# Start-up of the weight splitting and the Pool engine's entry into the tile loop in the raw-Bass ViT tower (tokenizer, SSM block, quantised FFN)

A Trainium2 kernel in raw Bass, reviewed for correctness before it was run.

## The reference

~~~python
import numpy as np
import jax
import jax.numpy as jnp
def _softmax(x, axis=-1):
    return jax.nn.softmax(x, axis=axis)
def _gelu(x):
    return jax.nn.gelu(x, approximate=True)
def _silu(x):
    return jax.nn.silu(x)
def _sigmoid(x):
    return jax.nn.sigmoid(x)
def _layernorm(x, axis=-1, eps=1e-05):
    m = jnp.mean(x, axis=axis, keepdims=True)
    v = jnp.var(x, axis=axis, keepdims=True)
    return (x - m) / jnp.sqrt(v + eps)
def _scatter_add(tgt, idx, src, axis=0):
    return tgt.at[idx].add(src)
def _segment_sum(src, seg, n):
    return jax.ops.segment_sum(src, seg, n)
kernel_name = 'mk_vit_tower_d1_tok_img1024_r4_81ce07'
def setup_inputs(seed: int=0):
    np.random.seed(seed)
    _w = jnp.asarray
    def _rec_inputs():
        import jax
        import jax.numpy as jnp
        _rk = jax.random.key(seed)
        x = -0.000125008 + 0.999885 * jax.random.normal(jax.random.fold_in(_rk, 1), (8, 64, 64, 64), jnp.float32)
        return x
    x = _rec_inputs()
    def _L0_tok_setup():
        import jax, jax.numpy as jnp
        import numpy as np
        C_IN = 64
        HIDDEN = 1024
        OUT = 256
        R = 2
        EPS = 1e-05
        def _xavier(key, fan_in, fan_out):
            limit = float(np.sqrt(6.0 / (fan_in + fan_out)))
            return jax.random.uniform(key, (fan_in, fan_out), jnp.float32, -limit, limit)
        def _pixel_unshuffle_tokens(x):
            B, C, H, W = x.shape
            h_pad, w_pad = ((R - H % R) % R, (R - W % R) % R)
            if h_pad or w_pad:
                x = jnp.pad(x, ((0, 0), (0, 0), (0, h_pad), (0, w_pad)))
                H, W = (H + h_pad, W + w_pad)
            Hr, Wr = (H // R, W // R)
            x = x.reshape(B, C, Hr, R, Wr, R)
            x = x.transpose(0, 2, 4, 1, 3, 5)
            return x.reshape(B, Hr * Wr, C * R * R)
        key = jax.random.key(seed)
        kx, k1, k2 = jax.random.split(key, 3)
        shuf = C_IN * R * R
        x = jax.random.normal(kx, (32, C_IN, 64, 64), jnp.float32)
        w1 = _xavier(k1, shuf, HIDDEN)
        b1 = jnp.zeros((HIDDEN,), jnp.float32)
        w2 = _xavier(k2, HIDDEN, OUT)
        b2 = jnp.zeros((OUT,), jnp.float32)
        gamma = jnp.ones((OUT,), jnp.float32)
        beta = jnp.zeros((OUT,), jnp.float32)
        return {'x': x, 'w1': w1, 'b1': b1, 'w2': w2, 'b2': b2, 'gamma': gamma, 'beta': beta}
    _L0_tok_all = _L0_tok_setup()
    _L0_tok_in = {k: v for k, v in _L0_tok_all.items() if k in ('w1', 'b1', 'w2', 'b2', 'gamma', 'beta')}
    del _L0_tok_all
    def _L0_attn_setup():
        import jax, jax.numpy as jnp
        import numpy as np
        from jax import lax
        D_MODEL = 256
        D_STATE = 128
        D_CONV = 4
        EXPAND = 2
        HEADDIM = 64
        D_INNER = EXPAND * D_MODEL
        NHEADS = D_INNER // HEADDIM
        CONV_DIM = D_INNER + 2 * D_STATE
        D_IN_PROJ = 2 * D_INNER + 2 * D_STATE + NHEADS
        EPS = 1e-05
        def _ssm_forward(x, in_proj_w, conv_w, conv_b, norm_w, out_proj_w, dt_bias, A_log, D_param):
            B, L, _ = x.shape
            zxbcdt = jnp.einsum('bld,ed->ble', x, in_proj_w)
            z = zxbcdt[..., :D_INNER]
            xBC = zxbcdt[..., D_INNER:D_INNER + CONV_DIM]
            dt = zxbcdt[..., D_INNER + CONV_DIM:]
            xBC_c = lax.conv_general_dilated(xBC.transpose(0, 2, 1), conv_w, window_strides=(1,), padding=[(D_CONV - 1, 0)], feature_group_count=CONV_DIM, dimension_numbers=('NCH', 'OIH', 'NCH'))
            xBC = jax.nn.silu((xBC_c + conv_b[None, :, None]).transpose(0, 2, 1))
            x_part = xBC[..., :D_INNER]
            B_part = xBC[..., D_INNER:D_INNER + D_STATE]
            C_part = xBC[..., D_INNER + D_STATE:]
            x_heads = x_part.reshape(B, L, NHEADS, HEADDIM)
            dt = jax.nn.softplus(dt + dt_bias)
            A = -jnp.exp(A_log)
            def step(state, inp):
                x_t, B_t, C_t, dt_t = inp
                decay = jnp.exp(A[None, :] * dt_t)
                state = state * decay[:, :, None, None] + (x_t * dt_t[:, :, None])[..., None] * B_t[:, None, None, :]
                y_t = jnp.einsum('bhpn,bn->bhp', state, C_t)
                return (state, y_t)
            state0 = jnp.zeros((B, NHEADS, HEADDIM, D_STATE), dtype=x.dtype)
            inputs = (jnp.moveaxis(x_heads, 1, 0), jnp.moveaxis(B_part, 1, 0), jnp.moveaxis(C_part, 1, 0), jnp.moveaxis(dt, 1, 0))
            _, y_seq = lax.scan(step, state0, inputs)
            y = jnp.moveaxis(y_seq, 0, 1).reshape(B, L, D_INNER)
            D_full = jnp.repeat(D_param, HEADDIM)
            y = y + x_part * D_full
            y = y * jax.nn.silu(z)
            y = y * jax.lax.rsqrt(jnp.mean(y * y, axis=-1, keepdims=True) + EPS) * norm_w
            return jnp.einsum('ble,de->bld', y, out_proj_w)
        key = jax.random.key(seed)
        ks = jax.random.split(key, 8)
        B, L = (2, 512)
        x = jax.random.normal(ks[0], (B, L, D_MODEL), dtype=jnp.float32)
        in_proj_w = jax.random.normal(ks[1], (D_IN_PROJ, D_MODEL), dtype=jnp.float32) * 0.02
        conv_w = jax.random.normal(ks[2], (CONV_DIM, 1, D_CONV), dtype=jnp.float32) * 0.2
        conv_b = jax.random.normal(ks[3], (CONV_DIM,), dtype=jnp.float32) * 0.02
        norm_w = jnp.ones((D_INNER,), dtype=jnp.float32)
        out_proj_w = jax.random.normal(ks[4], (D_MODEL, D_INNER), dtype=jnp.float32) * 0.02
        dt_bias = jax.random.normal(ks[5], (NHEADS,), dtype=jnp.float32) * 0.1
        A_log = jax.random.normal(ks[6], (NHEADS,), dtype=jnp.float32) * 0.1
        D_param = jnp.ones((NHEADS,), dtype=jnp.float32)
        return {'x': x, 'in_proj_w': in_proj_w, 'conv_w': conv_w, 'conv_b': conv_b, 'norm_w': norm_w, 'out_proj_w': out_proj_w, 'dt_bias': dt_bias, 'A_log': A_log, 'D_param': D_param}
    _L0_attn_all = _L0_attn_setup()
    _L0_attn_in = {k: v for k, v in _L0_attn_all.items() if k in ('in_proj_w', 'conv_w', 'conv_b', 'norm_w', 'out_proj_w', 'dt_bias', 'A_log', 'D_param')}
    del _L0_attn_all
    def _L0_ffn_setup():
        import jax, jax.numpy as jnp
        import numpy as np
        B, S, H, F, G = (8, 512, 256, 1024, 128)
        EPS = 1e-05
        def _dequant(q, scales, g):
            K, N = q.shape
            w = (q.astype(jnp.float32) - 128.0).reshape(K // g, g, N) * scales[:, None, :]
            return w.reshape(K, N)
        key = jax.random.key(seed)
        ks = jax.random.split(key, 8)
        x = jax.random.normal(ks[0], (B, S, H), dtype=jnp.float32)
        ln_gamma = jnp.ones((H,), jnp.float32)
        ln_beta = jnp.zeros((H,), jnp.float32)
        fc1_q = jax.random.randint(ks[1], (H, F), 0, 64, dtype=jnp.int32)
        fc2_q = jax.random.randint(ks[2], (F, H), 0, 64, dtype=jnp.int32)
        fc1_scales = jax.random.uniform(ks[3], (H // G, F), jnp.float32) * 0.02 + 0.001
        fc2_scales = jax.random.uniform(ks[4], (F // G, H), jnp.float32) * 0.02 + 0.001
        fc1_bias = jax.random.normal(ks[5], (F,), jnp.float32) * 0.02
        fc2_bias = jax.random.normal(ks[6], (H,), jnp.float32) * 0.02
        return {'x': x, 'ln_gamma': ln_gamma, 'ln_beta': ln_beta, 'fc1_q': fc1_q, 'fc1_scales': fc1_scales, 'fc1_bias': fc1_bias, 'fc2_q': fc2_q, 'fc2_scales': fc2_scales, 'fc2_bias': fc2_bias}
    _L0_ffn_all = _L0_ffn_setup()
    _L0_ffn_in = {k: v for k, v in _L0_ffn_all.items() if k in ('ln_gamma', 'ln_beta', 'fc1_q', 'fc1_scales', 'fc1_bias', 'fc2_q', 'fc2_scales', 'fc2_bias')}
    del _L0_ffn_all
    return {'x': x, 'L0_tok_w1': _L0_tok_in['w1'], 'L0_tok_b1': _L0_tok_in['b1'], 'L0_tok_w2': _L0_tok_in['w2'], 'L0_tok_b2': _L0_tok_in['b2'], 'L0_tok_gamma': _L0_tok_in['gamma'], 'L0_tok_beta': _L0_tok_in['beta'], 'L0_attn_in_proj_w': _L0_attn_in['in_proj_w'], 'L0_attn_conv_w': _L0_attn_in['conv_w'], 'L0_attn_conv_b': _L0_attn_in['conv_b'], 'L0_attn_norm_w': _L0_attn_in['norm_w'], 'L0_attn_out_proj_w': _L0_attn_in['out_proj_w'], 'L0_attn_dt_bias': _L0_attn_in['dt_bias'], 'L0_attn_A_log': _L0_attn_in['A_log'], 'L0_attn_D_param': _L0_attn_in['D_param'], 'L0_ffn_ln_gamma': _L0_ffn_in['ln_gamma'], 'L0_ffn_ln_beta': _L0_ffn_in['ln_beta'], 'L0_ffn_fc1_q': _L0_ffn_in['fc1_q'], 'L0_ffn_fc1_scales': _L0_ffn_in['fc1_scales'], 'L0_ffn_fc1_bias': _L0_ffn_in['fc1_bias'], 'L0_ffn_fc2_q': _L0_ffn_in['fc2_q'], 'L0_ffn_fc2_scales': _L0_ffn_in['fc2_scales'], 'L0_ffn_fc2_bias': _L0_ffn_in['fc2_bias']}
def reference(x, L0_tok_w1, L0_tok_b1, L0_tok_w2, L0_tok_b2, L0_tok_gamma, L0_tok_beta, L0_attn_in_proj_w, L0_attn_conv_w, L0_attn_conv_b, L0_attn_norm_w, L0_attn_out_proj_w, L0_attn_dt_bias, L0_attn_A_log, L0_attn_D_param, L0_ffn_ln_gamma, L0_ffn_ln_beta, L0_ffn_fc1_q, L0_ffn_fc1_scales, L0_ffn_fc1_bias, L0_ffn_fc2_q, L0_ffn_fc2_scales, L0_ffn_fc2_bias):
    import jax
    import jax.numpy as jnp
    def _L0_tok_ref(x, w1, b1, w2, b2, gamma, beta):
        import jax, jax.numpy as jnp
        import numpy as np
        C_IN = 64
        HIDDEN = 1024
        OUT = 256
        R = 2
        EPS = 1e-05
        def _xavier(key, fan_in, fan_out):
            limit = float(np.sqrt(6.0 / (fan_in + fan_out)))
            return jax.random.uniform(key, (fan_in, fan_out), jnp.float32, -limit, limit)
        def _pixel_unshuffle_tokens(x):
            B, C, H, W = x.shape
            h_pad, w_pad = ((R - H % R) % R, (R - W % R) % R)
            if h_pad or w_pad:
                x = jnp.pad(x, ((0, 0), (0, 0), (0, h_pad), (0, w_pad)))
                H, W = (H + h_pad, W + w_pad)
            Hr, Wr = (H // R, W // R)
            x = x.reshape(B, C, Hr, R, Wr, R)
            x = x.transpose(0, 2, 4, 1, 3, 5)
            return x.reshape(B, Hr * Wr, C * R * R)
        t = _pixel_unshuffle_tokens(x)
        h = jax.nn.gelu(jnp.einsum('btc,ch->bth', t, w1) + b1, approximate=False)
        y = jnp.einsum('bth,ho->bto', h, w2) + b2
        mu = jnp.mean(y, axis=-1, keepdims=True)
        var = jnp.mean(jnp.square(y - mu), axis=-1, keepdims=True)
        return (y - mu) * jax.lax.rsqrt(var + EPS) * gamma + beta
    def _L0_attn_ref(x, in_proj_w, conv_w, conv_b, norm_w, out_proj_w, dt_bias, A_log, D_param):
        import jax, jax.numpy as jnp
        import numpy as np
        from jax import lax
        D_MODEL = 256
        D_STATE = 128
        D_CONV = 4
        EXPAND = 2
        HEADDIM = 64
        D_INNER = EXPAND * D_MODEL
        NHEADS = D_INNER // HEADDIM
        CONV_DIM = D_INNER + 2 * D_STATE
        D_IN_PROJ = 2 * D_INNER + 2 * D_STATE + NHEADS
        EPS = 1e-05
        def _ssm_forward(x, in_proj_w, conv_w, conv_b, norm_w, out_proj_w, dt_bias, A_log, D_param):
            B, L, _ = x.shape
            zxbcdt = jnp.einsum('bld,ed->ble', x, in_proj_w)
            z = zxbcdt[..., :D_INNER]
            xBC = zxbcdt[..., D_INNER:D_INNER + CONV_DIM]
            dt = zxbcdt[..., D_INNER + CONV_DIM:]
            xBC_c = lax.conv_general_dilated(xBC.transpose(0, 2, 1), conv_w, window_strides=(1,), padding=[(D_CONV - 1, 0)], feature_group_count=CONV_DIM, dimension_numbers=('NCH', 'OIH', 'NCH'))
            xBC = jax.nn.silu((xBC_c + conv_b[None, :, None]).transpose(0, 2, 1))
            x_part = xBC[..., :D_INNER]
            B_part = xBC[..., D_INNER:D_INNER + D_STATE]
            C_part = xBC[..., D_INNER + D_STATE:]
            x_heads = x_part.reshape(B, L, NHEADS, HEADDIM)
            dt = jax.nn.softplus(dt + dt_bias)
            A = -jnp.exp(A_log)
            def step(state, inp):
                x_t, B_t, C_t, dt_t = inp
                decay = jnp.exp(A[None, :] * dt_t)
                state = state * decay[:, :, None, None] + (x_t * dt_t[:, :, None])[..., None] * B_t[:, None, None, :]
                y_t = jnp.einsum('bhpn,bn->bhp', state, C_t)
                return (state, y_t)
            state0 = jnp.zeros((B, NHEADS, HEADDIM, D_STATE), dtype=x.dtype)
            inputs = (jnp.moveaxis(x_heads, 1, 0), jnp.moveaxis(B_part, 1, 0), jnp.moveaxis(C_part, 1, 0), jnp.moveaxis(dt, 1, 0))
            _, y_seq = lax.scan(step, state0, inputs)
            y = jnp.moveaxis(y_seq, 0, 1).reshape(B, L, D_INNER)
            D_full = jnp.repeat(D_param, HEADDIM)
            y = y + x_part * D_full
            y = y * jax.nn.silu(z)
            y = y * jax.lax.rsqrt(jnp.mean(y * y, axis=-1, keepdims=True) + EPS) * norm_w
            return jnp.einsum('ble,de->bld', y, out_proj_w)
        return _ssm_forward(x, in_proj_w, conv_w, conv_b, norm_w, out_proj_w, dt_bias, A_log, D_param)
    def _L0_ffn_ref(x, ln_gamma, ln_beta, fc1_q, fc1_scales, fc1_bias, fc2_q, fc2_scales, fc2_bias):
        import jax, jax.numpy as jnp
        import numpy as np
        B, S, H, F, G = (8, 512, 256, 1024, 128)
        EPS = 1e-05
        def _dequant(q, scales, g):
            K, N = q.shape
            w = (q.astype(jnp.float32) - 128.0).reshape(K // g, g, N) * scales[:, None, :]
            return w.reshape(K, N)
        residual = x
        mu = jnp.mean(x, axis=-1, keepdims=True)
        var = jnp.mean(jnp.square(x - mu), axis=-1, keepdims=True)
        h = (x - mu) * jax.lax.rsqrt(var + EPS) * ln_gamma + ln_beta
        hf = h.reshape(-1, H)
        w1 = _dequant(fc1_q, fc1_scales, G)
        y = hf @ w1 + fc1_bias
        y = jax.nn.silu(y)
        w2 = _dequant(fc2_q, fc2_scales, G)
        z = y @ w2 + fc2_bias
        return residual + 0.5 * z.reshape(residual.shape)
    h = _L0_tok_ref(x, L0_tok_w1, L0_tok_b1, L0_tok_w2, L0_tok_b2, L0_tok_gamma, L0_tok_beta)
    h = h + _L0_attn_ref(_layernorm(h, axis=-1), L0_attn_in_proj_w, L0_attn_conv_w, L0_attn_conv_b, L0_attn_norm_w, L0_attn_out_proj_w, L0_attn_dt_bias, L0_attn_A_log, L0_attn_D_param)
    h = h + _L0_ffn_ref(_layernorm(h, axis=-1), L0_ffn_ln_gamma, L0_ffn_ln_beta, L0_ffn_fc1_q, L0_ffn_fc1_scales, L0_ffn_fc1_bias, L0_ffn_fc2_q, L0_ffn_fc2_scales, L0_ffn_fc2_bias)
    return h
_drawn_inputs = setup_inputs
def setup_inputs(seed=0):
    import zlib
    import numpy as np
    out = dict(_drawn_inputs(seed))
    spreads = {'L0_tok_b1': (0.0, 0.1),
     'L0_tok_b2': (0.0, 0.1),
     'L0_tok_gamma': (1.0, 0.2),
     'L0_tok_beta': (0.0, 0.1),
     'L0_attn_norm_w': (1.0, 0.2),
     'L0_attn_D_param': (1.0, 0.2),
     'L0_ffn_ln_gamma': (1.0, 0.2),
     'L0_ffn_ln_beta': (0.0, 0.1)}
    factors = {'L0_attn_dt_bias': 64.0,
     'L0_attn_A_log': 64.0,
     'L0_ffn_fc1_bias': 64.0,
     'L0_ffn_fc2_bias': 64.0}
    for name, (base, spread) in spreads.items():
        noise = np.random.default_rng([zlib.crc32(name.encode()), seed]).standard_normal(out[name].shape)
        drawn = base * np.exp(spread * noise) if base else spread * noise
        out[name] = jnp.asarray(drawn.astype(out[name].dtype))
    for name, factor in factors.items():
        out[name] = (out[name] * factor).astype(out[name].dtype)
    return out
~~~

## The kernel before

This version deadlocked:

~~~text
DeadlockException: Deadlock detected!
simulate(): machine quiescent with 30 timeline(s) still parked — deadlock:
  core 0 I-10749: parked on SemWait { wait: SyncWait { sync_type: semaphore, id: 132, ant_name: Some("tok_hi"), wait_mode: sem_ge_imm, wait_value: Some(1), wait_reg: None }, receive_overhead_ns: 7 }
  core 0 I-10751: parked on DeviceAcquire { device: Engine { engine: DVE, component: WAIT_STAGE }, role: OTHER, parts: DeviceParts { mask: 65535, mode: 0 } }
  core 0 I-10753: parked on DeviceAcquire { device: Engine { engine: DVE, component: WAIT_STAGE }, role: OTHER, parts: DeviceParts { mask: 65535, mode: 0 } }
  core 0 I-10755: parked on DeviceAcquire { device: Engine { engine: DVE, component: WAIT_STAGE }, role: OTHER, parts: DeviceParts { mask: 65535, mode: 0 } }
  core 0 I-10757: parked on DeviceAcquire { device: Engine { engine: DVE, component: WAIT_STAGE }, role: OTHER, parts: DeviceParts { mask: 65535, mode: 0 } }
  core 0 I-10759: parked on DeviceAcquire { device: Engine { engine: DVE, component: WAIT_STAGE }, role: OTHER, parts: DeviceParts { mask: 65535, mode: 0 } }
  core 0 I-10761: parked on DeviceAcquire { device: Engine { engine: DVE, component: WAIT_STAGE }, role: OTHER, parts: DeviceParts { mask: 65535, mode: 0 } }
  core 0 I-10763: parked on DeviceAcquire { device: Engine { engine: DVE, component: WAIT_STAGE }, role: OTHER, parts: DeviceParts { mask: 65535, mode: 0 } }
[cut]
~~~

Parts that the change does not touch are left out, as marked.

~~~python
from contextlib import ExitStack
import concourse.bass as bass
from concourse import mybir
ALU = mybir.AluOpType
ACT = mybir.ActivationFunctionType
F32 = mybir.dt.float32
F32R = mybir.dt.float32r
I32 = mybir.dt.int32
P = 128
EPS = 1e-5
class Count:
    def __init__(self, loop, per, extra):
        self.loop, self.per, self.extra = loop, per, extra
    def __add__(self, n):
        return Count(self.loop, self.per, self.extra + n)
    def __sub__(self, n):
        return Count(self.loop, self.per, self.extra - n)
    def __mul__(self, n):
        return Count(self.loop, self.per * n, self.extra * n)
    __radd__, __rmul__ = __add__, __mul__
class Loop:
    def __init__(self, eng, image, registers):
# ... lines 23 to 32 left out
def vit_tower(nc, x, tok_w1, tok_b1, tok_w2, tok_b2, tok_gamma, tok_beta, in_proj_w, conv_w, conv_b,
              norm_w, out_proj_w, dt_bias, A_log, D_param, ln_gamma, ln_beta, fc1_q, fc1_scales,
              fc1_bias, fc2_q, fc2_scales, fc2_bias, out):
    B, CIN, HH, WW = x.shape
    HR, WR = HH // 2, WW // 2
    L = HR * WR
    HID = tok_w1.shape[1]
    DM = tok_w2.shape[1]
    NH = dt_bias.shape[0]
    DI = out_proj_w.shape[1]
    HD = DI // NH
    NS = (conv_w.shape[0] - DI) // 2
    TAPS = conv_w.shape[2]
    HALO = TAPS - 1
    E_ALL = in_proj_w.shape[0]
    T = 2 * P
    TILES = B * L // T
    PER_B = L // T
    ROWS = T // WR
    NT = HID // P
    KM = DM // P
    KI = DI // P
    NCV = conv_w.shape[0] // P
    RING = 4
    assert CIN * 4 == 2 * P and KM == 2 and NS == P and PER_B == 4 and fc1_q.shape[1] == HID
    ctx = ExitStack()
    with ctx:
        def sb(name, shape, dt=F32):
            return ctx.enter_context(nc.sbuf_tensor(name, shape, dt))
        def sem(name):
            return ctx.enter_context(nc.semaphore(name))
# ... lines 64 to 119 left out
        S = sb("S", [P, DI])
# ... lines 121 to 137 left out
        def bank(name):
            return ctx.enter_context(nc.psum_tensor(name, [P, 512], F32))
# ... lines 140 to 158 left out
        w_hi = sem("w_hi")
        w_lo = sem("w_lo")
        beta_product = sem("beta_product")
        fcb_ready = sem("fcb_ready")
# ... lines 163 to 268 left out
        LOADS = []
# ... lines 270 to 272 left out
        HALF = NT // 2
        def parts(kind, i):
# ... lines 275 to 285 left out
            return [[w[:, 2 * i:2 * i + 2, :].rearrange("p k n -> p (k n)") for w in f2]]
        FIRST_PART, n_parts = [], 0
        for kind, i in LOADS:
            FIRST_PART.append(n_parts)
            n_parts += len(parts(kind, i))
        FIRST_PART.append(n_parts)
        IN_FC = [n for n, (kind, _) in enumerate(LOADS) if kind in ("f1", "f2")]
        TURNED = [n for n, (kind, _) in enumerate(LOADS) if kind in ("win", "wout")]
# ... lines 294 to 298 left out
        FC_SLOTS = 3
# ... lines 300 to 325 left out
        TOK_CONSTS = [
# ... lines 327 to 331 left out
        CONSTS = [
# ... lines 333 to 348 left out
        def _(sp):
# ... lines 350 to 378 left out
            def load_fc(o):
                n, slot = IN_FC[o], o % FC_SLOTS
                kind, i = LOADS[n]
                if o >= FC_SLOTS:
                    sp.wait_ge(w_lo, FIRST_PART[n - FC_SLOTS + 1])
                    if o - FC_SLOTS < 4:
                        sp.wait_ge(beta_product, o - FC_SLOTS + 1)
# ... lines 386 to 393 left out
                    sp.dma_start(sdst.rearrange("p (k n) -> p k n", n=DM),
                                 fc2_scales[2 * i:2 * (i + 1), :].partition_broadcast(P)).then_inc(scale_loaded[slot], 16)
            load_x(0, 0)
            for n, (kind, i) in enumerate(LOADS[:IN_FC[0]]):
                dst, s = stage[n], w_loaded[n]
                if kind == "w1":
                    for a in range(2):
                        sp.dma_start(dst[a * CIN:(a + 1) * CIN, :], W1ROWS[a, :, i, :]).then_inc(s, 16)
                elif kind == "w2":
                    sp.dma_start(dst.rearrange("p (k n) -> p k n", n=DM),
                                 tok_w2[i * HALF * P:(i + 1) * HALF * P, :].rearrange("(k p) n -> p k n", p=P)).then_inc(s, 16)
                elif kind == "win":
                    rows = min(4 * P, E_ALL - i * 4 * P)
                    full = rows // P
                    sp.dma_start(dst[:, 0:full * DM].rearrange("p (k n) -> p k n", n=DM),
                                 in_proj_w[i * 4 * P:(i * 4 + full) * P, :].rearrange("(k p) n -> p k n", p=P)).then_inc(s, 16)
                    if rows % P:
                        sp.dma_start(dst[0:NH, full * DM:(full + 1) * DM], in_proj_w[E_ALL - NH:E_ALL, :]).then_inc(s, 16)
                else:
                    sp.dma_start(dst.rearrange("p (k n) -> p k n", n=DI),
                                 out_proj_w.rearrange("(k p) n -> p k n", p=P)).then_inc(s, 16)
                if n == 3:
                    for dst, src in TOK_CONSTS:
                        sp.dma_start(dst, src, allow_slow_non_contiguous=True).then_inc(tok_const_loaded, 16)
                if n == 6:
                    for dst, src in CONSTS:
                        sp.dma_start(dst, src, allow_slow_non_contiguous=True).then_inc(const_loaded, 16)
                if n == 7:
                    load_x(1, 1)
            load_x(2, 2)
            sp.wait_ge(w_lo, FIRST_PART[4])
            for o in range(FC_SLOTS):
                load_fc(o)
            steps(sp, step)
            for c in range(2):
                sp.wait_ge(out_stored[c], at(16 * TILES))
        @block.gpsimd
        def _(pool):
            pool.memset(ident[:, :], 0.0).then_inc(ident_ready, 1)
            pool.memset(ident4[:, :, :], 0.0).then_inc(ident_ready, 1)
            pool.memset(notfirst[:, :], 1.0).then_inc(ident_ready, 1)
            pool.memset(zeros[:, :], 0.0).then_inc(ident_ready, 1)
            pool.memset(S[:, :], 0.0).then_inc(ident_ready, 1)
            pool.memset(mhalf[:, :], -0.5).then_inc(ident_ready, 1)
            pool.wait_ge(ident_ready, 6)
            pool.affine_select(out=ident[:, :], in_=ident[:, :], compare_op=ALU.not_equal, fill=1.0, base=0,
                               pattern=[[-1, P]], channel_multiplier=1).then_inc(ident_ready, 1)
            pool.affine_select(out=ident4[:, :, :], in_=ident4[:, :, :], compare_op=ALU.not_equal, fill=1.0,
                               base=0, pattern=[[0, 4], [-1, P]], channel_multiplier=1).then_inc(ident_ready, 1)
            pool.affine_select(out=notfirst[:, :], in_=notfirst[:, :], compare_op=ALU.not_equal, fill=0.0,
                               base=0, pattern=[[0, 1]], channel_multiplier=1).then_inc(ident_ready, 1)
            def scale_x(k, q, c):
                g, par = 2 * k + c, q % 2
                pool.wait_ge(xtm_done, at(g + 1))
                wait(pool, yintra_done, g)
                pool.tensor_tensor(heads(xdt[:, :]), heads(xtm[:, :]), per_head(dtt[:, par, c, :]),
                                   ALU.mult).then_inc(xdt_done, 1)
            def skip_x(k, c):
                g = 2 * k + c
                pool.wait_ge(xdt_done, at(g + 1))
                pool.tensor_tensor(heads(xtm[:, :]), heads(xtm[:, :]), per_head(dpar[:, :]),
                                   ALU.mult).then_inc(xd_done, 1)
            def decay_x(k, c):
                g = 2 * k + c
                pool.wait_ge(xdt_done, at(g + 1))
                pool.wait_ge(dlast_done, at(2 * g + 2))
                wait(pool, ds_done, g)
                pool.tensor_tensor(heads(xw[:, :]), heads(xdt[:, :]), per_head(dlast[:, :]),
                                   ALU.mult).then_inc(xw_done, 1)
            def decay_state(k, q, c):
                g, par = 2 * k + c, q % 2
                pool.wait_ge(yinter_done, at(g + 1))
                pool.wait_ge(pp_done, at(k + 1))
                wait(pool, s_done, g)
                pool.tensor_tensor(heads(S[:, :]), heads(S[:, :]), per_head(pp[:, par, 1, c, :]),
                                   ALU.mult).then_inc(s_decayed, 1)
            def split_x(j, q):
                pool.wait_ge(xs_hi, at(j + 1))
                pool.tensor_tensor(xs[1][:, :, :], xin[q % 2][:, :].rearrange("p (t b) -> p b t", b=2),
                                   xs[0][:, :, :], ALU.subtract).then_inc(xs_lo, 1)
            def add_skip(k, c):
                g = 2 * k + c
                pool.wait_ge(ya_done, at(g + 1))
                pool.wait_ge(xd_done, at(g + 1))
                pool.tensor_tensor(yb[:, c, :], yb[:, c, :], xtm[:, :], ALU.add).then_inc(skip_added, 1)
            def inverse_rms(k, c):
                g = 2 * k + c
                pool.wait_ge(msq_done, at(g + 1))
                pool.tensor_tensor(yr[:, c:c + 1], msq[:, c:c + 1], mhalf[:, :], ALU.pow).then_inc(yr_done, 1)
            def inverse_std(which, c, stats, stats_count, powers):
                pool.wait_ge(stats, at(stats_count))
                pool.tensor_tensor(rstd[:, which, c:c + 1], veps[:, which, c:c + 1], mhalf[:, :],
                                   ALU.pow).then_inc(powers, 1)
            def std_y(j, c):
                inverse_std(0, c, y_stats, 5 * (2 * j + c) + 4, pow_y)
            def std_h1(j, c):
                inverse_std(1, c, h1_stats, 3 * (2 * j + c) + 3, pow_h1)
            def std_h2(k, c):
                inverse_std(2, c, h2_stats, 4 * (2 * k + c) + 4, pow_h2)
            def std_x3(k, c):
                inverse_std(3, c, x3_stats, 3 * (2 * k + c) + 3, pow_x3)
            def residual(k, q, c):
                g, par = 2 * k + c, q % 2
                pool.wait_ge(x3_done, at(g + 1))
                wait(pool, out_ready, g - 3)
                pool.tensor_tensor(res[:, par, c, :], h2[:, c, :], x3[:, c, :], ALU.add).then_inc(res_steps, 1)
                pool.wait_ge(res_steps, at(2 * g + 1))
                pool.tensor_tensor(res[:, par, c, :], res[:, par, c, :], fb2[:, :], ALU.add).then_inc(res_steps, 1)
            def halo(j, q):
                wait(pool, taps, 3 * NCV * j)
                passed(pool)
                if q % PER_B == 0:
                    pool.memset(raw[:, :, 0:HALO], 0.0).then_inc(halo_ready, 1)
                else:
                    pool.tensor_copy(raw[:, :, 0:HALO], raw[:, :, T:T + HALO]).then_inc(halo_ready, 1)
            def step(k, q):
                j = k + 1
                if k == 0:
                    pool.wait_ge(const_loaded, 16 * len(CONSTS))
                if has_scan(k):
                    scale_x(k, q, 0)
                    skip_x(k, 0)
                    decay_x(k, 0)
                    add_skip(k, 0)
                    decay_state(k, q, 0)
                if has_next(k):
                    halo(j, q + 1)
                    std_y(j, 0)
                if has_scan(k):
                    inverse_rms(k, 0)
                if has_next(k):
                    std_h1(j, 0)
                    std_y(j, 1)
                if has_scan(k):
                    scale_x(k, q, 1)
                    std_h2(k, 0)
                if has_next(k):
                    std_h1(j, 1)
                if known(k, lambda m: m + 2 < TILES):
                    split_x(k + 2, q + 2)
                if has_scan(k):
                    decay_x(k, 1)
                    skip_x(k, 1)
                    std_x3(k, 0)
                    add_skip(k, 1)
                    decay_state(k, q, 1)
                    inverse_rms(k, 1)
                    if k == 0:
                        pool.wait_ge(dequant, len(IN_FC))
                        pool.wait_ge(const_ready, 1)
                    residual(k, q, 0)
                    std_h2(k, 1)
                    std_x3(k, 1)
                    residual(k, q, 1)
            split_x(0, 0)
            steps(pool, step)
        @block.scalar
        def _(act):
            def split_load(n):
                kind, i = LOADS[n]
                for p, (hi, lo) in enumerate(parts(kind, i)):
                    if n in TURNED:
                        act.wait_ge(w_turned, TURNED.index(n) + 1)
                    elif n in IN_FC:
                        act.wait_ge(dequant, IN_FC.index(n) + 1)
                    else:
                        act.wait_ge(*load_count(n))
                    if kind == "wout" and p >= 2:
                        act.wait_ge(w_lo, FIRST_PART[n] + p - 1)
                    act.activation(hi, part_source(n, p), ACT.Copy, scale=part_scale(n, p)).then_inc(w_hi, 1)
            def split_x(j, q):
                act.wait_ge(x_loaded[q % 2], at(32 * count_pairs(j, q)))
                wait(act, tok1_done, NT * j)
                act.activation(xs[0][:, :, :], xin[q % 2][:, :].rearrange("p (t b) -> p b t", b=2),
                               ACT.Copy).then_inc(xs_hi, 1)
            def x_and_b(k, c):
                g = 2 * k + c
                act.wait_ge(xT_done, at(g + 1))
                wait(act, skip_added, g)
                act.activation(xtm[:, :], trb[:, :], ACT.Copy).then_inc(xtm_done, 1)
                act.wait_ge(bT_done, at(g + 1))
                wait(act, ds_done, g)
                act.activation(btm[:, :], yib[:, 0:NS], ACT.Copy).then_inc(btm_done, 1)
            def y_turned(k, c):
                g = 2 * k + c
                act.wait_ge(yT_done, at(g + 1))
                wait(act, outp_done, g)
                act.activation(yT[0][:, :, :], trb[:, :].rearrange("p (k t) -> p k t", t=P),
                               ACT.Copy).then_inc(yT_hi, 1)
            def square(k, c):
                g = 2 * k + c
                act.wait_ge(gated, at(g + 1))
                wait(act, sq_done, g)
                wait(act, msq_done, g - 1)
                act.activation(sq[:, :], yb[:, c, :], ACT.Square, accum_out=ssum[:, c:c + 1]).then_inc(sq_done, 1)
            def hidden(i, func, bias, done, full, full_done, hi_done, lo_done, hid_free, between):
                for n in range(NT + 1):
                    if n < NT:
                        act.wait_ge(done, at(NT * i + n + 1))
                        wait(act, lo_done, NT * i + n + 1 - RING)
                        act.activation(full[:, n % RING, :], wide[n % 2][:, 0:T], func,
                                       bias=bias[:, n:n + 1]).then_inc(full_done, 1)
                    if n >= 1:
                        if n == 1:
                            wait(act, *hid_free)
                        act.wait_ge(full_done, at(NT * i + n))
                        act.activation(hid[0][:, n - 1, :], full[:, (n - 1) % RING, :], ACT.Copy).then_inc(hi_done, 1)
                    between(n)
            def step(k, q):
                j, i = k + 1, k - 1
                def in_tok1(n):
                    if k == -1 and n in (3, 6):
                        split_load(1 + n // 3)
                    if has_scan(k) and n == 1:
                        x_and_b(k, 0)
                    if n == NT - 1:
                        act.preload_act_table_set("silu_and_others")
                if k == -1:
                    act.wait_ge(tok_const_loaded, 16 * len(TOK_CONSTS))
                if has_next(k):
                    hidden(j, ACT.Gelu, b1c, tok1_done, hfull, gelu_done, tok_hi, tok_lo,
                           (fc2_done, 2 * (j - 2)), in_tok1)
                else:
                    for n in range(NT):
                        in_tok1(n)
                if has_scan(k):
                    square(k, 0)
                    y_turned(k, 0)
                if has_prev(k):
                    act.wait_ge(fT_done, at(i + 1))
                    wait(act, fc1_done, NT * i)
                    act.activation(fT[0][:, :, :], yxb[:, :].rearrange("p (k t) -> p k t", t=T),
                                   ACT.Copy).then_inc(fT_hi, 1)
                if has_scan(k):
                    x_and_b(k, 1)
                if k == -1:
                    for n in TURNED:
                        if n == TURNED[-1]:
                            act.wait_ge(const_loaded, 16 * len(CONSTS))
                        split_load(n)
                if known(k, lambda i: i + 2 < TILES):
                    split_x(k + 2, q + 2)
                if k == 0:
                    for n in IN_FC:
                        split_load(n)
                if has_prev(k):
                    hidden(i, ACT.Silu, fcb, fc1_done, ffull, silu_done, fc_hi, fc_lo,
                           (tok2_done, 2 * j + 2) if has_next(k) else (fc2_done, 2 * i), lambda n: None)
                if has_next(k):
                    act.wait_ge(uT_done, at(j + 1))
                    wait(act, dt_done, j)
                    act.activation(uT[0][:, :, :], trb[:, :].rearrange("p (k t) -> p k t", t=T),
                                   ACT.Copy).then_inc(uT_hi, 1)
                if has_scan(k):
                    square(k, 1)
                if has_scan(k) and not has_next(k):
                    y_turned(k, 1)
                if has_next(k):
                    act.wait_ge(halo_ready, at(j + 1))
                    for n in range(NCV):
                        m = NCV * j + n
                        act.wait_ge(xbc_done, at(m + 1))
                        act.activation(raw[:, n, HALO:HALO + T], wide[n % 2][:, 0:T], ACT.Copy).then_inc(raw_done, 1)
                        wait(act, xc_done, m - 2)
                        act.activation(acc[:, n % 3, :], wide[n % 2][:, 0:T], ACT.Identity,
                                       scale=cw[:, n, HALO:TAPS], bias=cb[:, n:n + 1]).then_inc(tap0_done, 1)
                        if n == 0 and has_scan(k):
                            y_turned(k, 1)
                        if n >= 2:
                            conv_silu(k, j, n - 2)
                    for c in range(2):
                        act.wait_ge(z_done, at(2 * j + c + 1))
                        wait(act, gated, 2 * j - 1 + c)
                        act.activation(sz[:, c, :], wide[c][:, :], ACT.Silu).then_inc(sz_done, 1)
                    for n in range(NCV - 2, NCV):
                        conv_silu(k, j, n)
                    act.preload_act_table_set("natural_log_exp_and_others")
                    if k == -1:
                        act.activation(expa[:, :, :], alog[:, :, :], ACT.Exp).then_inc(expa_ready, 1)
                    act.wait_ge(dt_vec, at(4 * j + 1))
                    act.activation(dab[:, :, :], dtr[:, :, :], ACT.Abs).then_inc(dt_act, 1)
                    act.wait_ge(dt_act, at(4 * j + 1))
                    act.activation(dex[:, :, :], dab[:, :, :], ACT.Exp, scale=-1.0).then_inc(dt_act, 1)
                    act.wait_ge(dt_act, at(4 * j + 2))
                    act.activation(dln[:, :, :], dex[:, :, :], ACT.Ln, bias=1.0).then_inc(dt_act, 1)
                    act.wait_ge(dt_vec, at(4 * j + 3))
                    wait(act, decT_done, j)
                    act.activation(dec[:, :, :], da[:, :, :], ACT.Exp, scale=-1.0).then_inc(dt_act, 1)
                    act.preload_act_table_set("gelu_and_others")
            def conv_silu(k, j, n):
                act.wait_ge(taps, at(3 * (NCV * j + n - n % 2) + 2 * HALO - 1 + n % 2))
                if n == 0:
                    wait(act, xT_done, 2 * j)
                    wait(act, bT_done, 2 * j)
                    wait(act, yinter_done, 2 * j)
                act.activation(xc[:, n, :], acc[:, n % 3, :], ACT.Silu).then_inc(xc_done, 1)
            def count_pairs(j, q):
                return j // 2 + 1 if isinstance(j, int) else Count(j.loop, j.per // 2, j.extra // 2 + 1)
            split_load(0)
            split_load(1)
            split_x(0, 0)
            steps(act, step)
        @block.tensor
        def _(pe):
            def product(dst, pairs):
                n = len(pairs)
                for m, (lhs, rhs) in enumerate(pairs):
                    pe.matmul(dst, lhs[0], rhs[0], start=(m == 0), stop=False)
                    pe.matmul(dst, lhs[0], rhs[1], start=False, stop=False)
                    last = pe.matmul(dst, lhs[1], rhs[0], start=False, stop=(m == n - 1))
                return last
            def turn_load(n):
# ... lines 706 to 708 left out
                if TURNED.index(n) >= 2:
                    pe.wait_ge(w_lo, FIRST_PART[n - 1])
                if kind == "win":
                    rows = min(4 * P, E_ALL - i * 4 * P)
# ... lines 713 to 838 left out
            def step(k, q):
# ... lines 840 to 862 left out
                if k == -1:
                    turn_load(TURNED[0])
                    pe.wait_ge(w_lo, FIRST_PART[4])
                if has_next(k):
                    if has_scan(k):
# ... lines 868 to 891 left out
                if k == 1:
                    pe.wait_ge(w_lo, FIRST_PART[-1])
                if has_prev(k):
                    pe.wait_ge(fT_lo, at(i + 1))
# ... lines 896 to 927 left out
                if has_next(k):
                    if k == -1:
                        pe.wait_ge(w_lo, FIRST_PART[7])
                    pe.wait_ge(uT_lo, at(j + 1))
                    channels(k, j, 0)
# ... lines 933 to 938 left out
                if has_next(k):
                    channels(k, j, 1)
                    if k == -1:
                        pe.wait_ge(w_lo, FIRST_PART[8])
                    wait(pe, scan_done, 4 * j)
                    for c in range(2):
# ... lines 945 to 969 left out
            pe.wait_ge(ident_ready, 9)
            pe.wait_ge(w_lo, FIRST_PART[2])
            steps(pe, step)
        @block.vector
        def _(dve):
            def dequantise(n):
# ... lines 976 to 978 left out
                dve.scalar_tensor_tensor(out=stage[n], in0=stage[n].bitcast(I32), scalar=-128.0,
                                         in1=scale_stage[o % FC_SLOTS], op0=ALU.add, op1=ALU.mult).then_inc(dequant, 1)
            def split_load(n):
                kind, i = LOADS[n]
                for p, (hi, lo) in enumerate(parts(kind, i)):
                    dve.wait_ge(w_hi, FIRST_PART[n] + p + 1)
                    dve.scalar_tensor_tensor(out=lo, in0=part_source(n, p), scalar=part_scale(n, p), in1=hi,
                                             op0=ALU.mult, op1=ALU.subtract).then_inc(w_lo, 1)
            def fc1_bias_sum():
                dve.wait_ge(beta_product, 4)
# ... lines 989 to 1110 left out
            def step(k, q):
                j, i = k + 1, k - 1
                for n in range(NT):
# ... lines 1114 to 1123 left out
                        if n == 2:
                            multiply_up(k)
                        if n == 4:
                            scan(k, 0, 1)
                            keep_last(k, 0, 1)
                        if n == 5:
                            mask(k, 0, 1)
                        if n == 6:
                            keep_products(k, q)
                    if has_prev(k) and n == 3:
                        norm_f(i, 1)
                    if k == -1 and n in (3, 6):
                        split_load(1 + n // 3)
                if k == -1:
                    split_load(TURNED[0])
                    dve.wait_ge(tok_const_loaded, 16 * len(TOK_CONSTS))
                if has_scan(k):
                    own_part(k, 0)
                    gate(k, 0)
                    state(k, q, 0)
                if has_next(k):
                    make_y(j, 0)
                    moments(rows_y(j, 0))
                    centre_y(j, 0)
                if k == -1:
                    split_load(TURNED[1])
                if has_scan(k):
                    mean_square(k, 0)
                    y_lo(k, 0)
                if has_prev(k):
                    dve.wait_ge(fT_hi, at(i + 1))
                    dve.tensor_tensor(fT[1][:, :, :], yxb[:, :].rearrange("p (k t) -> p k t", t=T), fT[0][:, :, :],
                                      ALU.subtract).then_inc(fT_lo, 1)
                if has_next(k):
                    make_h1(j, q + 1, 0)
                    make_y(j, 1)
                    moments(rows_h1(j, q + 1, 0), rows_y(j, 1))
                    centre_y(j, 1)
                if k == -1:
                    split_load(TURNED[2])
                if has_scan(k):
                    scan(k, 1, 0)
                    keep_last(k, 1, 0)
                if has_next(k):
                    make_h1(j, q + 1, 1)
                if has_scan(k):
                    mask(k, 1, 0)
                    make_h2(k, q, 0)
                rows = []
                if has_next(k):
                    rows.append(rows_h1(j, q + 1, 1))
                if has_scan(k):
                    rows.append(rows_h2(k, 0))
                moments(*rows)
                if k == -1:
                    dve.wait_ge(const_loaded, 16 * len(CONSTS))
                    split_load(TURNED[3])
                if k == 0:
                    dve.tensor_scalar(fb2[:, :], fb2[:, :], 0.5, None, ALU.mult).then_inc(const_ready, 1)
                    dequantise(IN_FC[0])
                for n in range(NT):
                    if has_scan(k) and n == NT - 1:
                        from_state(k, q, 1)
                    if has_prev(k):
                        hidden_lo(i, n, ffull, fc_hi, fc_lo)
                    if has_next(k) and n in (1, 4):
                        norm_u(j, q + 1, n // 4)
                    if has_scan(k) and n == 2:
                        scan(k, 1, 1)
                        keep_last(k, 1, 1)
                    if has_scan(k) and n == 3:
                        mask(k, 1, 1)
                    if k == 0 and n == 4:
                        for m in IN_FC:
                            if m + 1 in IN_FC:
                                dequantise(m + 1)
                            split_load(m)
                        fc1_bias_sum()
                    if has_scan(k) and n == 5:
                        make_x3(k, 0)
                        moments(rows_x3(k, 0))
                if has_scan(k):
                    own_part(k, 1)
                if has_next(k):
                    dve.wait_ge(uT_hi, at(j + 1))
                    dve.tensor_tensor(uT[1][:, :, :], trb[:, :].rearrange("p (k t) -> p k t", t=T), uT[0][:, :, :],
                                      ALU.subtract).then_inc(uT_lo, 1)
                if has_scan(k):
                    gate(k, 1)
                    state(k, q, 1)
                if has_prev(k):
                    output(i, q - 1, 0)
                if has_scan(k):
                    norm_f(k, 0)
                    mean_square(k, 1)
                    y_lo(k, 1)
                if has_next(k):
                    convolve(j, 0)
                    step_bias(j)
                    convolve(j, 2)
                if has_scan(k):
                    make_h2(k, q, 1)
                    moments(rows_h2(k, 1))
                if has_next(k):
                    convolve(j, 4)
                if has_scan(k):
                    make_x3(k, 1)
                    moments(rows_x3(k, 1))
                if has_next(k):
                    time_steps(j, q + 1)
                if has_prev(k):
                    output(i, q - 1, 1)
            def output(i, q, c):
                dve.wait_ge(fc2_done, at(2 * i + c + 1))
                dve.wait_ge(res_steps, at(4 * i + 2 * c + 2))
                wait(dve, out_stored[c], 16 * i)
                dve.tensor_tensor(ob[:, c, :], tmb[:, 0:DM], res[:, q % 2, c, :], ALU.add).then_inc(out_ready, 1)
            def convolve(j, n):
                seq = 3 * (NCV * j + n)
                for t in range(1, TAPS):
                    for m in (n, n + 1):
                        if t == 1:
                            dve.wait_ge(tap0_done, at(NCV * j + m + 1))
                            dve.wait_ge(raw_done, at(NCV * j + m + 1))
                        else:
                            dve.wait_ge(taps, at(seq + 2 * (t - 2) + (m - n) + 1))
                        o = HALO - t
                        dve.scalar_tensor_tensor(out=acc[:, m % 3, :], in0=raw[:, m, o:o + T],
                                                 scalar=cw[:, m, HALO - t:HALO - t + 1], in1=acc[:, m % 3, :],
                                                 op0=ALU.mult, op1=ALU.add).then_inc(taps, 1)
            def step_bias(j):
                dve.wait_ge(dt_done, at(j + 1))
                dve.tensor_tensor(dtr[:, :, :], bcb[:, 0:2 * NH].rearrange("p (c h) -> p c h", c=2), dtb[:, :, :],
                                  ALU.add).then_inc(dt_vec, 1)
            def time_steps(j, q):
                par = q % 2
                dve.wait_ge(dt_vec, at(4 * j + 1))
                dve.wait_ge(dt_act, at(4 * j + 3))
                dve.scalar_tensor_tensor(out=dtt[:, par, :, :], in0=dtr[:, :, :], scalar=0.0, in1=dln[:, :, :],
                                         op0=ALU.max, op1=ALU.add).then_inc(dt_vec, 1)
                if j == 0:
                    dve.wait_ge(expa_ready, 1)
                dve.wait_ge(dt_vec, at(4 * j + 2))
                dve.tensor_tensor(da[:, :, :], dtt[:, par, :, :], expa[:, :, :], ALU.mult).then_inc(dt_vec, 1)
                dve.wait_ge(dt_act, at(4 * j + 4))
                dve.tensor_scalar(decz[:, par, :, :], dec[:, :, :], notfirst[:, 0:1], None,
                                  ALU.mult).then_inc(dt_vec, 1)
            def multiply_up(k):
                dve.wait_ge(decT_done, at(k + 1))
                dve.tensor_tensor_scan(pT[:, :], tmb[0:2 * NH, 0:P], zeros[0:2 * NH, :], 1.0, ALU.mult,
                                       ALU.add).then_inc(pT_done, 1)
            def keep_products(k, q):
                dve.wait_ge(ppT_done, at(k + 1))
                dve.tensor_copy(pp[:, q % 2, :, :, :].rearrange("p a c h -> p (a c h)"),
                                tmb[:, P:P + 4 * NH]).then_inc(pp_done, 1)
            steps(dve, step)
_INS = ['x', 'L0_tok_w1', 'L0_tok_b1', 'L0_tok_w2', 'L0_tok_b2', 'L0_tok_gamma', 'L0_tok_beta',
        'L0_attn_in_proj_w', 'L0_attn_conv_w', 'L0_attn_conv_b', 'L0_attn_norm_w', 'L0_attn_out_proj_w',
        'L0_attn_dt_bias', 'L0_attn_A_log', 'L0_attn_D_param', 'L0_ffn_ln_gamma', 'L0_ffn_ln_beta',
        'L0_ffn_fc1_q', 'L0_ffn_fc1_scales', 'L0_ffn_fc1_bias', 'L0_ffn_fc2_q', 'L0_ffn_fc2_scales',
        'L0_ffn_fc2_bias']
_OUTS = [((8, 1024, 256), 'float32')]
def kernel(**inputs):
    import numpy as _np
    import concourse.bacc as _bacc
    from concourse import mybir as _mybir
    from concourse.bass_utils import run_bass_kernel_spmd as _run
    nc = _bacc.Bacc("TRN2", target_bir_lowering=False, num_devices=1)
    arrays, args = {}, []
    for name in _INS:
        a = _np.ascontiguousarray(inputs[name])
        arrays[f"in_{name}_dram"] = a
        args.append(nc.dram_tensor(f"in_{name}_dram", a.shape, _mybir.dt.from_np(a.dtype), kind="ExternalInput").ap())
    for i, (shape, dtype) in enumerate(_OUTS):
        dt = _mybir.dt.from_np(_np.dtype(dtype))
        args.append(nc.dram_tensor(f"out_{i}_dram", shape, dt, kind="ExternalOutput").ap())
    vit_tower(nc, *args)
    r = _run(nc, [arrays], core_ids=[0])
    got = tuple(r.results[0][f"out_{i}_dram"] for i in range(len(_OUTS)))
    return got[0]
~~~

## The change

Each weight is kept as a rounded high part written by ScalarE and a residual low part written by VectorE, and TensorE multiplies both. The change has VectorE produce the low parts of the first two loads before it enters its steps, so that `w_lo` reaches the count TensorE waits for. It also has the Pool engine wait until the first staged load has been split before it starts its own steps, where it begins to write working buffers.

~~~diff
--- before.py
+++ after.py
@@ -545,8 +545,9 @@
                     std_h2(k, 1)
                     std_x3(k, 1)
                     residual(k, q, 1)
             split_x(0, 0)
+            pool.wait_ge(w_lo, FIRST_PART[1])
             steps(pool, step)
         @block.scalar
         def _(act):
             def split_load(n):
@@ -1275,8 +1276,10 @@
             def keep_products(k, q):
                 dve.wait_ge(ppT_done, at(k + 1))
                 dve.tensor_copy(pp[:, q % 2, :, :, :].rearrange("p a c h -> p (a c h)"),
                                 tmb[:, P:P + 4 * NH]).then_inc(pp_done, 1)
+            split_load(0)
+            split_load(1)
             steps(dve, step)
 _INS = ['x', 'L0_tok_w1', 'L0_tok_b1', 'L0_tok_w2', 'L0_tok_b2', 'L0_tok_gamma', 'L0_tok_beta',
         'L0_attn_in_proj_w', 'L0_attn_conv_w', 'L0_attn_conv_b', 'L0_attn_norm_w', 'L0_attn_out_proj_w',
         'L0_attn_dt_bias', 'L0_attn_A_log', 'L0_attn_D_param', 'L0_ffn_ln_gamma', 'L0_ffn_ln_beta',
~~~

## The check

The check is the build for the chip, then a run in the instruction-level simulator with its race detector on. The run must end, and the outputs must be finite and agree with the reference within bounds. The ways it can end:

A. it passes
B. a data race: two accesses to the same memory (SBUF, PSUM or DRAM) that nothing orders, a PSUM bank conflict among them
C. a semaphore race: a wait that different increments can meet, or an increment or clear that is not ordered with a wait and can change what the wait sees
D. deadlock or hang: instructions wait on each other for ever, whether the build finds the cycle, the simulator stops, or the run times out
E. NaN or inf turns up in an output or on the way
F. wrong values: finite, but they differ from the reference by more than the check allows
G. a read of memory that was never written or still holds another tile's data, or an access out of bounds
H. the build refuses the kernel: no space, an operand or instruction that the hardware rules do not allow, or a check of the builder such as low-precision accumulation
I. the chip stops the program with an error

## The review, before the run

**The old deadlock.** TensorE's prologue has `pe.wait_ge(w_lo, FIRST_PART[2])`. In the old version, VectorE's first `split_load` in the visible code was `split_load(1 + n // 3)` with n = 3, that is load 2. It came after a wait on `tok_hi`, which needs TensorE's first product. Loads 0 and 1 never got a low part, which matches VectorE parked on `tok_hi` >= 1. The two new calls supply exactly `FIRST_PART[2]` increments.

**Order of parts on both engines.** ScalarE issues loads 0 and 1, then 2 and 3 at n = 3 and 6, then TURNED, then IN_FC. VectorE now follows the same order. Its wait `FIRST_PART[n] + p + 1` on `w_hi` therefore names the right part. Only VectorE's `split_load` is seen to increment `w_lo`, so no other increment can meet a wait early.

**New cycles.**
- VectorE's prologue waits only for `w_hi`. ScalarE's first two splits wait only for their DMAs, and SP issues these with no wait on VectorE.
- Pool runs `split_x(0, 0)` before its new wait, so `xs_lo` is not held back. The nine `ident_ready` increments come earlier still.
- At k = -1, n = 3, ScalarE reaches `split_load(2)` after gelu 3, which needs no `tok_lo` (3 + 1 - RING = 0). Gelu 4 needs `tok_lo` = 1, and VectorE gives that before its own n = 3.
- SP's `sp.wait_ge(w_lo, FIRST_PART[4])` is met by loads 2 and 3 inside that same loop.

**Pool against the staging memory.** At k = -1 Pool's first write is `pool.memset(raw[:, :, 0:HALO], 0.0)`, and `wait(pool, taps, 3 * NCV * j)` gives nothing at j = 0. If stage 0 lies over `raw`, the new wait orders ScalarE's and VectorE's reads before the memset, since `w_lo` follows `w_hi`. The count covers load 0 only. It would be too small if `raw`'s halo columns also touched another stage. The stage allocation is not shown, but three FC slots guarded by `FIRST_PART[4]` suggest that some of loads 1 to 3 share the FC slots and load 0 sits elsewhere. This place deserves the least trust.

**DMA to VectorE.** VectorE does not wait on `w_loaded`. The order runs through ScalarE's wait and its `w_hi` increment, as for loads 2 and 3.

**Pool's `split_x`.** `xs[1]` is rewritten only after `xs_hi`. ScalarE gives that after `wait(act, tok1_done, NT * j)`, so TensorE has finished the previous tile. `xin` reuse depends on `load_x`, which is not shown. Pool's order `std_h1`, `split_x(k + 2)`, `decay_x` closes no loop: ScalarE's matching split needs `add_skip(k, 0)`, which Pool has already issued.

**Pool's own chains.** `skip_x` and `decay_x` wait on `xdt_done`, and the second half of `residual` waits on `res_steps` 2g + 1. The Trainium skill's "GPSIMD Engine Reference" says program order does not synchronise the Q7 cores with each other. These chains work on equal partitions and carry explicit waits as well.

**FFN start.** `residual` at k = 0 waits for `dequant` = len(IN_FC). VectorE gives the last of these at n = 4, before its `make_x3` at n = 5, which Pool's `std_x3` needs earlier in the same step.

**Shapes and numerics.** The new calls reuse a helper already used for loads 2 and 3. `xin - xs[0]` uses the same "p (t b) -> p b t" view as the high part. The split adds no new approximation. Large positive `dt_bias` and `A_log` drive `exp(-da)` to zero.

**What remains.** The old run stopped before the first tile product, so that run tested nothing later. The unseen allocation and TensorE code could still hold a missing order. No visible line supports a concrete failure.

Chances: A 0.69, B 0.13, C 0.02, D 0.06, E 0.01, F 0.04, G 0.03, H 0.01, I 0.01.

Forecast: A

## The result

The version passed the check.

## Why

**The cycle in the old version.** In code order, TensorE has `pe.wait_ge(w_lo, FIRST_PART[2])` before `steps(pe, step)`. ScalarE has the wait on `tok1_done` inside `hidden`, ahead of the copy that increments `tok_hi`. VectorE entered `steps(dve, step)` directly. Its first visible `split_load` is `split_load(1 + n // 3)` at n = 3, behind the parked wait on `tok_hi` >= 1.

So VectorE waited for ScalarE, ScalarE for TensorE's product, and TensorE for a `w_lo` that only VectorE's `split_load` is seen to raise. Loads 0 and 1 had no VectorE call in the visible code.

**What broke the cycle.** `split_load(0)` and `split_load(1)` now stand before `steps(dve, step)`. Each makes one `w_lo` increment per part, so together they give exactly `FIRST_PART[2]`. They wait only on `w_hi`, which ScalarE raises in its own `split_load(0)` and `split_load(1)` after the DMAs. The other edit only adds a wait, and an added wait cannot free a parked engine, so the two calls are the cure.

One call alone would leave `w_lo` below `FIRST_PART[2]` and the same cycle. Both calls placed after `steps(dve, step)` would leave the cycle as it was. Neither was run.

**Later splits.** At k = -1 ScalarE issues `split_load(2)` at n = 3, after gelu 3, whose `tok_lo` bound is 3 + 1 - RING = 0. Gelu 4 needs one `tok_lo`, and gelus 6 and 7 need three and four. Going by the order of `step`, VectorE gives the fourth at n = 3 before its own `split_load(2)`, so neither engine waits for something behind it. The lines that call the low part for the tokenizer are left out; the finished run agrees with this order.

**Order of parts.** VectorE's wait is `dve.wait_ge(w_hi, FIRST_PART[n] + p + 1)`, which names the right part only if ScalarE splits in LOADS order. It does: 0, 1, then 2 and 3, then TURNED, then IN_FC. For loads outside TURNED and IN_FC ScalarE waits on `load_count(n)`, so its `w_hi` increment also carries the arrival of the stage to VectorE.

**Pool's wait.** `pool.wait_ge(w_lo, FIRST_PART[1])` follows `split_x(0, 0)`, so `xs_lo` is already issued. VectorE's prologue needs nothing from Pool, so no cycle closes. The count means "load 0 is split" only because VectorE calls load 0 first. With the two calls swapped, load 1's increments would count towards it and Pool could pass while load 0 was still being read; not run.

**What is not settled.** No run shows the two `split_load` calls without Pool's wait, so it is unknown whether that wait was needed. Whether stage 0 lies over `raw` or another Pool buffer cannot be read from the code shown. The pass says that the detector found no unordered access in this version.

## On a chip

The Trainium skill's "ScalarE: Activation LUTs" gives per-function error budgets, 400 ULP for exp, and the kernel uses Gelu, Silu, Exp and Ln in long chains. Whether the simulator evaluates those same tables is not shown. No chip run is shown.

## The review in hindsight

The forecast was right. The deciding step was to count: "The two new calls supply exactly `FIRST_PART[2]` increments", set against TensorE's prologue wait. The review then asked whether the new waits close a cycle of their own and answered from the lines: VectorE's prologue needs only `w_hi`, and Pool issues `split_x(0, 0)` before its wait.

The gelu count at k = -1 also mattered. It showed that ScalarE's `split_load(2)` comes after a gelu that needs no `tok_lo`, so that split could not lock the two engines again. The review did not count gelus 6 and 7, on which `split_load(3)` also rests; the section Why does.

The review marked Pool's wait as the least trusted place because the stage allocation is left out, and gave a race 0.13. The pass does not confirm its guess that load 0's stage sits apart from the FC slots; on this point it shows only that the version ran without a reported race. The run shows no step of the review to be wrong.

## What to carry to other kernels

When several engines count one semaphore against a shared list of work, list for each engine which items it processes and where, and check that every item raises every counter that another engine waits for before its own loop. Here two items had a high part and no low part, and the old run hung on exactly that. When a missing call is added in a prologue, check that it depends on nothing behind the waiting engines, and that it follows the order which gives the cumulative counts their meaning.
